# A change to a kernel

A Trainium2 kernel in raw Bass. Each change is traced through the code before it is run; then its result is given, and at the end why.

## The inputs

From the reference program:

~~~python
kernel_name = 'mk_xattn_ffn_d2_seqx_r4_ea1f86'
~~~

The reference program's inputs, by name, type and shape:

~~~text
x: float32 [16, 256, 512]
ctx_2048: float32 [16, 256, 512]
L0_xattn_theta_w: float32 [128, 256]
L0_xattn_theta_b: float32 [128]
L0_xattn_phi_w: float32 [128, 256]
L0_xattn_phi_b: float32 [128]
L0_xattn_g_w: float32 [128, 256]
L0_xattn_g_b: float32 [128]
L0_xattn_ln_gamma: float32 [128, 512]
L0_xattn_ln_beta: float32 [128, 512]
L0_xattn_out_w: float32 [256, 128]
L0_xattn_out_b: float32 [256]
L0_ffn_W_base: float32 [512, 512]
L0_ffn_b_base: float32 [512]
L0_ffn_W_router: float32 [8, 512]
L0_ffn_A_w: float32 [8, 8, 512]
L0_ffn_B_w: float32 [8, 512, 8]
L1_xattn_gamma: float32 []
L1_ffn_router_weight: float32 [512, 64]
L1_ffn_gate_proj: float32 [64, 512, 192]
L1_ffn_up_proj: float32 [64, 512, 192]
L1_ffn_down_proj: float32 [64, 192, 512]
~~~

## The kernel

This version passes the check below. Parts that the changes do not touch are left out, as marked.

~~~python
from contextlib import ExitStack
import numpy as np
import concourse.bass as bass
from concourse import mybir
ALU = mybir.AluOpType
ACT = mybir.ActivationFunctionType
X = mybir.AxisListType.X
F32 = mybir.dt.float32
F32R = mybir.dt.float32r
I32 = mybir.dt.int32
U32 = mybir.dt.uint32
P = 128
EPS = 1e-5
class Step:
    def __init__(self, line, run):
        self.line, self.run, self.waited, self.count = line, run, False, None
class Line:
    def __init__(self, sem):
        self.sem, self.items = sem, []
    def wait(self, *steps):
        for s in steps:
            if s is not None:
                s.waited = True
                self.items.append(("wait", s))
    def do(self, run, *after):
        self.wait(*after)
        self.last = Step(self, run)
        self.items.append(("do", self.last))
        return self.last
    def dma(self, run, done, *after):
        self.wait(*after)
        mark = done.next()
        self.items.append(("dma", (run, done.sem)))
        return mark
    def number(self):
        n = 0
        for kind, s in self.items:
            if kind == "do" and s.waited:
                n += 1
                s.count = n
    def play(self, engine):
        reached = {}
        for kind, s in self.items:
            if kind == "wait":
                sem, count = (s.line.sem, s.count) if isinstance(s, Step) else (s.sem, s.count)
                if reached.get(id(sem), 0) < count:
# ... lines 47 to 54 left out
class Mark:
    def __init__(self, sem, count):
        self.sem, self.count, self.waited = sem, count, True
class Arrivals:
    def __init__(self, sem):
        self.sem, self.count = sem, 0
    def next(self):
        self.count += 16
        return Mark(self.sem, self.count)
class Bank:
    def __init__(self, ap):
        self.ap, self.free = ap, []
class Ring:
    def __init__(self, banks):
        self.banks, self.n = banks, 0
    def take(self):
        self.n += 1
        return self.banks[(self.n - 1) % len(self.banks)]
def build(nc, a, out, slots_dram, dims):
    B, HALF, T, L, NHEAD, DQ, NE, NEXP, CAP, TOPK, NRANK = (
        dims[k] for k in ("B", "HALF", "T", "L", "NHEAD", "DQ", "NE", "NEXP", "CAP", "TOPK", "NRANK"))
    C = T // P
    NR = NE * NRANK
    NF = NR + 1
    ROWS = B * HALF * P
    INNER = dims["INNER"]
    IC = INNER // 2
    ROW = T + 1 + NEXP
    NSLOT = NEXP * CAP
    SCALE = float(DQ) ** -0.5
    SK = 3 * DQ
    SKM = SK + 2
    HPH = NHEAD // HALF
    stack = ExitStack()
    with stack:
        def sem(name):
            return stack.enter_context(nc.semaphore(name))
        def sb(name, shape, dt=F32, on=stack):
            return on.enter_context(nc.sbuf_tensor(name, shape, dt))
        PE, DVE, ACTE, POOL, SP = (Line(sem(n)) for n in ("pe_done", "dve_done", "act_done", "pool_done", "sp_done"))
        def arrivals(name):
            return Arrivals(sem(name))
        psum = [stack.enter_context(nc.psum_tensor(f"bank{i}", [P, 512], F32)) for i in range(8)]
        banks = [Bank(t) for t in psum]
        def mm(bank_ap, lhsT, rhs, start, stop, *after):
            return PE.do(lambda e: e.matmul(bank_ap, lhsT, rhs, start=start, stop=stop), *after)
        def tr(bank_ap, src, ident_ap, *after):
            return PE.do(lambda e: e.transpose(bank_ap, src, ident_ap), *after)
        small = ExitStack()
        stack.enter_context(small)
        ident = sb("ident", [P, P])
        ones = sb("ones", [P, P])
        def A(name, shape, dt=F32):
            return sb(name, shape, dt, small)
# ... lines 109 to 126 left out
        gamma1 = A("gamma1", [P, 1])
        rows = [A(f"row{i}", [P, HALF, ROW]) for i in range(2)]
        fill_row = rows[0]
        weights_in = arrivals("weights_in")
        def load(dst, src):
            return SP.dma(lambda e: e.dma_start(dst, src), weights_in)
        NX = 4
# ... lines 134 to 139 left out
        def load_batch(b):
            xb, cb = x_buf[b % NX], ctx_buf[b % 2]
            mx = SP.dma(lambda e: e.dma_start(xb[:, :, :], a["x"][b].rearrange("(h p) t -> p h t", p=P)),
                        x_in[b % NX], *x_free[b % NX])
            mc = SP.dma(lambda e: e.dma_start(cb[:, :, :], a["ctx"][b].rearrange("(h p) t -> p h t", p=P)),
                        ctx_in[b % 2], *ctx_free[b % 2])
            loaded[b] = (mx, mc)
# ... lines 147 to 159 left out
        load(route_w[:, :, :], a["route_w"].rearrange("(c p) o -> p c o", p=P))
        weights_ready = load(gamma1[:, :], a["gamma1"])
        q_st = [A(f"q_stack{i}", [SKM, NHEAD, T], F32R) for i in range(2)]
        k_st = [A(f"k_stack{i}", [SKM, NHEAD, T], F32R) for i in range(2)]
        v_t = [A(f"v_t{i}", [P, C, NHEAD, 2 * DQ]) for i in range(2)]
        max_col = [A(f"max_col{i}", [P, C, SKM]) for i in range(2)]
        m0 = POOL.do(lambda e: e.memset(ident[:, :], 0.0))
        ident_ok = POOL.do(lambda e: e.affine_select(out=ident[:, :], in_=ident[:, :], compare_op=ALU.not_equal,
                                                     fill=1.0, base=0, pattern=[[-1, P]], channel_multiplier=1), m0)
        ones_ok = POOL.do(lambda e: e.memset(ones[:, :], 1.0))
        mw_ok = POOL.do(lambda e: e.memset(mean_w[:, :], 1.0 / P))
        below_ok = POOL.do(lambda e: e.affine_select(out=below[:, :], in_=ones[:, :], compare_op=ALU.is_gt, fill=0.0,
                                                     base=0, pattern=[[1, P]], channel_multiplier=-1), ones_ok)
# ... lines 173 to 178 left out
        for c in range(2):
            dst = fill_row[:, c, T:T + 1].bitcast(I32)
            fill_ok = POOL.do(lambda e, d=dst, c=c: e.iota(d, pattern=[[0, 1]], base=ROWS + c * P,
                                                           channel_multiplier=1), f0)
        rn = POOL.do(lambda e: e.iota(row_no[:, :], pattern=[[P, 2]], base=0, channel_multiplier=1,
                                      allow_small_or_imprecise_dtypes=True))
        for i in range(2):
            POOL.do(lambda e, t=max_col[i]: e.memset(t[:, :, :], 0.0))
            consts_ok2 = POOL.do(lambda e, t=v_t[i]: e.memset(t[:, :, :, :], 1.0))
            consts_ok = DVE.do(lambda e, t=k_st[i]: e.memset(t[SK:SKM, :, :].bitcast(F32), 1.0))
        slots_filled = arrivals("slots_filled")
        EG = NEXP // 4
        for g in range(4):
            dst = slots_dram[g * EG * CAP:(g + 1) * EG * CAP, :].rearrange("(e c p) w -> p e c w", c=2, p=P)
            for e_ in range(EG):
                d = slots_dram[(g * EG + e_) * CAP:(g * EG + e_ + 1) * CAP, :].rearrange("(c p) w -> p c w", p=P)
                fm = SP.dma(lambda e, d=d: e.dma_start(d, fill_row[:, :, :]), slots_filled, fill_ok, f0)
        spare = out[ROWS:ROWS + CAP, :].rearrange("(c p) t -> p c t", p=P)
# ... lines 197 to 200 left out
        g_sb = A("g_sb", [P, T])
        prob = A("prob", [P, C, T])
        prob_t = A("prob_t", [P, C, T])
        lat = A("lat", [P, T])
        x_t = A("x_t", [P, HALF, C, P])
        x_t4 = A("x_t4", [P, HALF, C, P])
        hi = A("hi", [P, HALF, T], F32R)
        lo = A("lo", [P, HALF, T], F32R)
        row_stat = A("row_stat", [P, HALF, 6])
        row_mv = A("row_mv", [P, HALF, 2])
        row_rstd = A("row_rstd", [P, HALF])
# ... lines 212 to 226 left out
        gate = A("gate", [P, HALF, 2, NE])
        gated = A("gated", [P, HALF, NF])
        gated_t = A("gated_t", [NF, HALF, P])
        p_t = [A(f"p_t{i}", [P, T]) for i in range(4)]
        q_max = [A(f"q_max{i}", [P, C]) for i in range(2)]
        pair_sb = [A(f"pair_sb{i}", [P, T]) for i in range(2)]
        sum_inv = A("sum_inv", [P, C, 2])
        att_q = [A(f"att_q{i}", [P, C, 2, 2 * DQ]) for i in range(2)]
        r_max = A("r_max", [P, HALF])
        r_sum = A("r_sum", [P, HALF])
# ... lines 237 to 244 left out
        over = A("over", [P, HALF, NEXP])
        grid = A("grid", [P, HALF, NEXP])
        slot8 = A("slot8", [P, HALF, TOPK])
        slot_i = [A(f"slot_i{i}", [P, HALF, TOPK], I32) for i in range(2)]
        gated_one = DVE.do(lambda e: e.memset(gated[:, :, :], 1.0))
        seen_ok = DVE.do(lambda e: e.memset(seen[:, :], 0.0))
        for line in (PE, ACTE, DVE, POOL):
            line.wait(weights_ready, consts_ok, consts_ok2, ident_ok, below_ok, mw_ok, rn, gated_one, seen_ok)
        s_ring, st_ring, pv_ring = Ring(banks[0:2]), Ring(banks[2:4]), Ring(banks[4:5])
        prep_ring, side_ring = Ring(banks[5:7]), Ring(banks[7:8])
        last = {}
        g = last.get
        def norm_stats(src, st, m, r, ready):
            for i in range(HALF):
                s = DVE.do(lambda e, i=i: e.bn_stats(st[:, i, :], src[i]), *ready)
                agg = DVE.do(lambda e, i=i: e.bn_aggr(m[:, i, :], st[:, i, :]), s)
            v = POOL.do(lambda e: e.tensor_scalar(r[:, :], m[:, :, 1], EPS, None, ALU.add), agg)
            return POOL.do(lambda e: e.tensor_tensor(r[:, :], r[:, :], neg_half[:, :], ALU.pow), v)
        def norm_apply(src, dst, m, r, *after):
            for i in range(HALF):
                o = DVE.do(lambda e, i=i: e.tensor_scalar(dst[i], src[i], m[:, i, 0:1], r[:, i:i + 1],
                                                          ALU.subtract, ALU.mult), *after)
            return o
        def halves(t):
            return [t[:, i, 0:T] for i in range(HALF)]
        heads_done = []
        ready3 = {}
        k_in = [arrivals(f"k_in{i}") for i in range(2)]
        q_in = [arrivals(f"q_in{i}") for i in range(2)]
        def prepare(b):
            xb, cb = x_buf[b % NX], ctx_buf[b % 2]
            x_ok, c_ok = loaded[b]
            def split_hi(src, src_ok):
                return ACTE.do(lambda e: e.copy(hi[:, :, :], src), src_ok, g("stacked"))
            def stack_rows(dst, part, places, done, *after):
                for n in places:
                    for hq in range(HPH):
                        last["stacked"] = SP.dma(lambda e, n=n, hq=hq: e.dma_start(
                            dst[n * DQ:(n + 1) * DQ, hq:NHEAD:HPH, :].bitcast(F32),
                            part[hq * DQ:(hq + 1) * DQ, :, :].bitcast(F32)),
                            done, g(("s_mm", b - 2)), g(("st_mm", b - 2)), *after)
                return last["stacked"]
            def split_lo(src, h_ok):
                return DVE.do(lambda e: e.tensor_tensor(lo[:, :, :], src, hi[:, :, :].bitcast(F32), ALU.subtract),
                              h_ok, stacked)
            w = norm_stats(halves(xb), row_stat, row_mv, row_rstd, [x_ok])
            yield
            yield
            xn_ok = norm_apply(halves(xb), halves(xn), row_mv, row_rstd, w, g("xn_read"))
            yield
            def project(wt, src, dst, col, rdy):
                bk = prep_ring.take()
                for k in range(HALF):
                    m = mm(bk.ap[:, :], wt[:, k, :], src[:, k, :], k == 0, k == HALF - 1, rdy, *bk.free)
                s = ACTE.do(lambda e: e.activation(dst[:, :], bk.ap[:, :], ACT.Identity, bias=lat_b[:, col:col + 1]),
                            m, g("scores_mm"))
                bk.free = [s]
                return s
# ... lines 303 to 315 left out
            for c in range(C):
                bk = prep_ring.take()
                m = mm(bk.ap[:, :], theta[:, c * P:(c + 1) * P], phi[:, :], True, True, th_ok, phi_ok, *bk.free)
                r = DVE.do(lambda e, bk=bk, c=c: e.tensor_reduce(neg_max[:, c:c + 1], bk.ap[:, :], X, ALU.max), m,
                           g("latent_exp"))
                r = DVE.do(lambda e, c=c: e.tensor_scalar(neg_max[:, c:c + 1], neg_max[:, c:c + 1], -1.0, None,
                                                          ALU.mult), r)
                s = ACTE.do(lambda e, bk=bk, c=c: e.activation(prob[:, c, :], bk.ap[:, :], ACT.Exp,
                                                              bias=neg_max[:, c:c + 1], accum_out=exp_sum[:, c:c + 1]),
                            r, g("prob_tr"), g("exp_sum_read"))
                bk.free = [s]
                if c % 2 or c == 0:
                    yield
            last["scores_mm"], last["latent_exp"] = m, s
            r = DVE.do(lambda e: e.reciprocal(exp_sum[:, :], exp_sum[:, :]), s)
            norm = [DVE.do(lambda e, c=c: e.tensor_scalar(prob[:, c, :], prob[:, c, :], exp_sum[:, c:c + 1],
                                                          None, ALU.mult), r) for c in range(C)]
            last["exp_sum_read"] = norm[-1]
            yield
            for j in range(C):
                bk = prep_ring.take()
                for c in range(C):
                    m = tr(bk.ap[:, c * P:(c + 1) * P], prob[:, c, j * P:(j + 1) * P], ident[:, :], norm[c], *bk.free)
                s = ACTE.do(lambda e, bk=bk, j=j: e.copy(prob_t[:, j, :], bk.ap[:, :]), m, g("lat_mm"))
                bk.free = [s]
                if j % 2:
                    yield
            last["prob_tr"] = m
            bk = prep_ring.take()
            for j in range(C):
                m = mm(bk.ap[:, :], g_sb[:, j * P:(j + 1) * P], prob_t[:, j, :], j == 0, j == C - 1, s, g_ok, *bk.free)
# ... lines 347 to 359 left out
            for j2 in range(C // 2):
                bk = prep_ring.take()
                for j in range(2):
                    for k in range(HALF):
                        m = tr(bk.ap[:, (j * HALF + k) * P:(j * HALF + k + 1) * P],
                               cb[:, k, (2 * j2 + j) * P:(2 * j2 + j + 1) * P], ident[:, :], c_ok, *bk.free)
                for j in range(2):
                    s = ACTE.do(lambda e, bk=bk, j=j, j2=j2: e.activation(
                        v_t[b % 2][:, 2 * j2 + j, :, 0:DQ],
                        bk.ap[:, j * HALF * P:(j + 1) * HALF * P].rearrange("p (h d) -> p h d", d=DQ),
                        ACT.Copy, scale=gamma1[:, 0:1]), m, g(("pv_mm", b - 2)))
                bk.free = [s]
            vt_ok, ctx_tr = s, m
            stacked = g("stacked")
            h_ok = split_hi(cb[:, :, :], c_ok)
            stack_rows(k_st[b % 2], hi, (0, 1), k_in[b % 2], h_ok)
            yield
            k_read = split_lo(cb[:, :, :], h_ok)
            ks_ok = stack_rows(k_st[b % 2], lo, (2,), k_in[b % 2], k_read)
            yield
            bk = prep_ring.take()
# ... lines 381 to 412 left out
            for k in range(HALF):
                bk = prep_ring.take()
                for c in range(C):
                    m = tr(bk.ap[:, c * P:(c + 1) * P], xn[:, k, c * P:(c + 1) * P], ident[:, :], xn_ok, *bk.free)
                t_ok = ACTE.do(lambda e, bk=bk, k=k: e.copy(x_t[:, k, :, :],
                                                           bk.ap[:, :].rearrange("p (c q) -> p c q", c=C)),
                               m, g("ffn_mm"))
                bk.free = [t_ok]
            xn_read = m
            yield
            bk = prep_ring.take()
            W1 = NE + NR
            for k in range(HALF):
# ... lines 426 to 481 left out
            h_ok = split_hi(xn[:, :, :], xn_ok)
            stack_rows(q_st[b % 2], hi, (0, 2), q_in[b % 2], h_ok)
            yield
            last["xn_read"] = q_read = split_lo(xn[:, :, :], h_ok)
            qs_ok = stack_rows(q_st[b % 2], lo, (1,), q_in[b % 2], q_read)
            ready3[b] = (qs_ok, ks_ok, vt_ok, x2)
            yield
        pt_free = [None] * 4
        attended, rows_ok, col_ok = {}, {}, {}
        tails = []
        def score_chunk(H, c):
            b, h = divmod(H, NHEAD)
            qs_ok, ks_ok, _, _ = ready3[b]
            bk = s_ring.take()
            m = mm(bk.ap[:, :], q_st[b % 2][0:SK, h, c * P:(c + 1) * P], k_st[b % 2][0:SK, h, :], True, True,
                   qs_ok, ks_ok, *bk.free)
            last[("s_mm", b)] = m
            r = DVE.do(lambda e: e.tensor_reduce(q_max[H % 2][:, c:c + 1], bk.ap[:, :], X, ALU.max), m)
            bk.free = [r]
            if c == C - 1:
                mc = max_col[H % 2]
                m1 = DVE.do(lambda e: e.tensor_scalar(mc[:, :, SK].bitcast(F32R), q_max[H % 2][:, :], -1.0, None,
                                                      ALU.mult), r, g(("mc_tr", H % 2)))
                col_ok[H] = DVE.do(lambda e: e.scalar_tensor_tensor(out=mc[:, :, SK + 1], in0=q_max[H % 2][:, :],
                                                                    scalar=-1.0, in1=mc[:, :, SK], op0=ALU.mult,
                                                                    op1=ALU.subtract), m1)
        def max_rows(H):
            b, h = divmod(H, NHEAD)
            mc = max_col[H % 2]
            bk = side_ring.take()
            for c in range(C):
                m = tr(bk.ap[0:SKM, c * P:(c + 1) * P], mc[:, c, :], ident[:, :], col_ok[H], *bk.free)
            last[("mc_tr", H % 2)] = m
            s = ACTE.do(lambda e: e.copy(q_st[b % 2][SK:SKM, h, :], bk.ap[SK:SKM, :]), m, g(("st_mm", b - 2)))
            bk.free = [s]
            rows_ok[H] = s
        pv_bank = {}
        def key_chunk(H, j):
            b, h = divmod(H, NHEAD)
            bk = st_ring.take()
            m = mm(bk.ap[:, :], k_st[b % 2][0:SKM, h, j * P:(j + 1) * P], q_st[b % 2][0:SKM, h, :], True, True,
                   rows_ok[H], *bk.free)
            last[("st_mm", b)] = m
            slot = (H * C + j) % 4
            s = ACTE.do(lambda e: e.activation(p_t[slot][:, :], bk.ap[:, :], ACT.Exp, scale=SCALE), m, pt_free[slot])
            bk.free = [s]
            return H, j, slot, s
        def weighted(H, j, slot, s):
            b, h = divmod(H, NHEAD)
            if j == 0 and h % 2 == 0:
                pv_bank[H // 2] = pv_ring.take()
            pv = pv_bank[H // 2]
            base = 2 * DQ * (h % 2)
            m = mm(pv.ap[base:base + 2 * DQ, :], v_t[b % 2][:, j, h, :], p_t[slot][:, :], j == 0, j == C - 1, s,
                   ready3[b][2], *(pv.free if j == 0 and h % 2 == 0 else []))
            pt_free[slot] = m
            last[("pv_mm", b)] = m
            if j == C - 1:
                heads_done.append(H)
            if j == C - 1 and h % 2 == 1:
                pair = H // 2
                cp = ACTE.do(lambda e: e.copy(pair_sb[pair % 2][:, :], pv.ap[:, :]), m, g(("pair_tr", pair - 2)))
                pv.free = [cp]
                tails.append(finish_pair(pair, cp))
        def finish_pair(pair, cp):
            b, h = divmod(2 * pair, NHEAD)
            half, n = h // HPH, pair % 2
            bk = side_ring.take()
            for c in range(C):
                m = tr(bk.ap[:, c * P:(c + 1) * P], pair_sb[n][:, c * P:(c + 1) * P], ident[:, :], cp, *bk.free)
            last[("pair_tr", pair)] = m
            turned = bk.ap[:, :].rearrange("p (c i s d) -> p c i s d", c=C, i=2, s=2)
            r = DVE.do(lambda e: e.reciprocal(sum_inv[:, :, :], turned[:, :, :, 1, 0]), m)
            for c in range(C):
                o = DVE.do(lambda e, c=c: e.tensor_tensor(
                    att_q[half][:, c, n, :].rearrange("p (i d) -> p i d", i=2), turned[:, c, :, 0, :],
                    sum_inv[:, c, :].unsqueeze(2).to_broadcast([P, 2, DQ]), ALU.mult), r, g(("att_tr", half)))
            bk.free = [o]
            yield
            if n == 1:
                bk = side_ring.take()
                for c in range(C):
                    m = tr(bk.ap[:, c * P:(c + 1) * P], att_q[half][:, c, :, :].rearrange("p n w -> p (n w)"),
                           ident[:, :], o, *bk.free)
                last[("att_tr", half)] = m
                xb = x_buf[b % NX]
                x3 = DVE.do(lambda e: e.tensor_tensor(xb[:, half, :], bk.ap[:, :], xb[:, half, :], ALU.add), m,
                            ready3[b][3])
                bk.free = [x3]
                attended[(b, half)] = x3
            yield
# ... lines 573 to 663 left out
        def piece(gen):
            try:
                next(gen)
                return True
            except StopIteration:
                return False
        def run_all(gen):
            while piece(gen):
                pass
        AHEAD = 2
        SLOTS = NHEAD * C
        load_batch(1)
        run_all(prepare(0))
        for H in range(AHEAD):
# ... lines 678 to 680 left out
        preparing = prepare(1)
        preparing_batch = 1
        dispatching = None
        pending = None
        for n in range(B * SLOTS):
            b, s = divmod(n, SLOTS)
            H, j = divmod(n, C)
            if s == 8 and b + 2 < B:
                load_batch(b + 2)
            if s == SLOTS - AHEAD * C and preparing_batch == b + 1:
                run_all(preparing)
            now = key_chunk(H, j)
            for _ in range(2 if n % 4 == 0 else 1):
                if not piece(preparing) and preparing_batch + 1 < B and preparing_batch + 1 in loaded:
                    preparing_batch += 1
                    preparing = prepare(preparing_batch)
            if H + AHEAD < B * NHEAD:
                score_chunk(H + AHEAD, j)
            if tails and not piece(tails[0]):
                tails.pop(0)
            if pending is not None:
                weighted(*pending)
            pending = now
            if j == 2 and H + 1 < B * NHEAD:
                max_rows(H + 1)
            if s == 5 and b >= 1:
                if dispatching is not None:
                    run_all(dispatching)
                dispatching = dispatch(b - 1)
            if dispatching is not None:
                piece(dispatching)
        weighted(*pending)
        for tail in tails:
            run_all(tail)
        if dispatching is not None:
            run_all(dispatching)
        run_all(dispatch(B - 1))
        end_a = [PE.last, ACTE.last, DVE.last]
        sent_all = [m for m in sent_mark if m is not None]
        small.close()
        NB = 6
        W = lambda name, shape, dt=F32: sb(name, shape, dt)
        gu = [W(f"gate_up{i}", [P, C, 2 * INNER]) for i in range(NB)]
        dn = [W(f"down{i}", [IC, 2, T]) for i in range(NB)]
        xe = [W(f"x_slots{i}", [P, 2, ROW]) for i in range(NB)]
        xet = [W(f"x_slots_t{i}", [P, C, P]) for i in range(3)]
        act_g = [W(f"silu{i}", [P, INNER]) for i in range(2)]
        hid = [W(f"hidden{i}", [P, INNER]) for i in range(2)]
        hid_t = [W(f"hidden_t{i}", [IC, 2, P]) for i in range(2)]
        ye = [W(f"y_slots{i}", [P, 2, T]) for i in range(2)]
        e_in = [arrivals(f"expert_in{i}") for i in range(NB)]
        added = [arrivals(f"added{i}") for i in range(2)]
        xt_ring, gu_ring, ht_ring, y_ring = (Ring(banks[2 * i:2 * i + 2]) for i in range(4))
        e_mark, y_mark, added_mark = {}, {}, [None, None]
        xslot_read, gu_read, dn_read = {}, {}, {}
        SP.wait(*end_a, *sent_all, *[m for m in out_marks if m])
        def load_expert(e_):
            i = e_ % NB
            src = slots_dram[e_ * CAP:(e_ + 1) * CAP, :].rearrange("(c p) w -> p c w", p=P)
            SP.dma(lambda e: e.dma_start(gu[i][:, :, :], a["gate_up"][e_]), e_in[i], gu_read.get(e_ - NB))
            SP.dma(lambda e: e.dma_start(dn[i][:, :, :], a["down"][e_]), e_in[i], dn_read.get(e_ - NB))
            e_mark[e_] = SP.dma(lambda e: e.dma_start(xe[i][:, :, :], src), e_in[i], xslot_read.get(e_ - NB),
                                y_mark.get(e_ - NB))
        st = {}
        def turn(u):
            e_, s = divmod(u, 2)
            i = e_ % NB
            bk = xt_ring.take()
            for c in range(C):
                m = tr(bk.ap[:, c * P:(c + 1) * P], xe[i][:, s, c * P:(c + 1) * P], ident[:, :], e_mark[e_], *bk.free)
            o = DVE.do(lambda e: e.tensor_copy(xet[u % 3][:, :, :], bk.ap[:, :].rearrange("p (c q) -> p c q", c=C)), m,
                       st.get(("gu_mm", u - 3)))
            bk.free = [o]
            st[("xt", u)] = o
        def up(u):
            e_, s = divmod(u, 2)
            i = e_ % NB
            bk = gu_ring.take()
            for c in range(C):
                m = mm(bk.ap[:, 0:2 * INNER], xet[u % 3][:, c, :], gu[i][:, c, :], c == 0, c == C - 1, st[("xt", u)],
                       *bk.free)
            st[("gu_mm", u)] = gu_read[e_] = m
            o = ACTE.do(lambda e: e.activation(act_g[u % 2][:, :], bk.ap[:, 0:INNER], ACT.Silu), m,
                        st.get(("hid", u - 2)))
            h = DVE.do(lambda e: e.tensor_tensor(hid[u % 2][:, :], bk.ap[:, INNER:2 * INNER], act_g[u % 2][:, :],
                                                 ALU.mult), o, st.get(("hid_tr", u - 2)))
            bk.free = [h]
            st[("hid", u)] = h
        def turn_hidden(u):
            bk = ht_ring.take()
            for n in range(2):
                m = tr(bk.ap[0:IC, n * P:(n + 1) * P], hid[u % 2][:, n * IC:(n + 1) * IC], ident[:, :], st[("hid", u)],
                       *bk.free)
            st[("hid_tr", u)] = m
            o = ACTE.do(lambda e: e.copy(hid_t[u % 2][:, :, :], bk.ap[0:IC, 0:2 * P].rearrange("p (n q) -> p n q", n=2)),
                        m, st.get(("y_mm", u - 2)))
            bk.free = [o]
            st[("ht", u)] = o
        def down(u):
            e_, s = divmod(u, 2)
            i = e_ % NB
            bk = y_ring.take()
            for n in range(2):
                m = mm(bk.ap[:, :], hid_t[u % 2][:, n, :], dn[i][:, n, :], n == 0, n == 1, st[("ht", u)], *bk.free)
            st[("y_mm", u)] = dn_read[e_] = m
            o = ACTE.do(lambda e: e.activation(ye[e_ % 2][:, s, :], bk.ap[:, :], ACT.Copy,
                                               scale=xe[i][:, s, T + 1 + e_:T + 2 + e_]), m, added_mark[e_ % 2])
            bk.free = [o]
            st[("y", u)] = xslot_read[e_] = o
            if s == 1:
                prev = y_mark.get(e_ - 1)
                for q in range(2):
                    y_mark[e_] = POOL.dma(lambda e, q=q: e.indirect_dma_start(
                        out=out, out_offset=bass.IndirectOffsetOnAxis(ap=xe[i][:, q, T:T + 1].bitcast(U32), axis=0),
                        in_=ye[e_ % 2][:, q, :], in_offset=None, compute_op=ALU.add),
                        added[e_ % 2], o, st[("y", u - 1)], prev, e_mark[e_])
                added_mark[e_ % 2] = y_mark[e_]
        U = 2 * NEXP
        for e_ in range(min(NB - 2, NEXP)):
            load_expert(e_)
        for line in (DVE, ACTE, PE, POOL):
            line.wait(*end_a)
        for line in (DVE, ACTE):
            line.wait(*sent_all)
        for t in range(-3, U):
            if t >= 0 and t % 2 == 0 and t // 2 + NB - 2 < NEXP:
                load_expert(t // 2 + NB - 2)
            if 0 <= t + 3 < U:
                turn(t + 3)
            if 0 <= t + 2 < U:
                up(t + 2)
            if 0 <= t + 1 < U:
                turn_hidden(t + 1)
            if t >= 0:
                down(t)
        SP.wait(*[m for m in added_mark if m], *[m for m in out_marks if m], fill_mark, *sent_all)
        lines = (("tensor", PE), ("vector", DVE), ("scalar", ACTE), ("gpsimd", POOL), ("sync", SP))
        for _, line in lines:
            line.number()
        block = stack.enter_context(nc.Block())
        @block.tensor
        def _(e):
            PE.play(e)
        @block.vector
        def _(e):
            DVE.play(e)
        @block.scalar
        def _(e):
            ACTE.play(e)
        @block.gpsimd
        def _(e):
            POOL.play(e)
        @block.sync
        def _(e):
            SP.play(e)
def kernel(x, ctx_2048, L0_xattn_theta_w, L0_xattn_theta_b, L0_xattn_phi_w, L0_xattn_phi_b, L0_xattn_g_w,
# ... lines 837 to 842 left out
    B, rows, T = x.shape
    HALF = rows // P
    NE, NRANK, _ = L0_ffn_A_w.shape
    NEXP, D, INNER = L1_ffn_gate_proj.shape
    dims = dict(B=B, HALF=HALF, T=T, L=L0_xattn_theta_w.shape[0], NHEAD=8, DQ=rows // 8, NE=NE, NRANK=NRANK,
                NEXP=NEXP, CAP=2 * (2 * 512 * 8) // NEXP, TOPK=8, INNER=INNER, LORA_SCALE=16.0 / NRANK)
    CAP = dims["CAP"]
# ... lines 850 to 868 left out
    aps = {k[3:]: nc.dram_tensor(k, v.shape, mybir.dt.from_np(v.dtype), kind="ExternalInput").ap()
           for k, v in arrays.items()}
    out = nc.dram_tensor("out_rows", (B * rows + CAP, T), F32, kind="ExternalOutput").ap()
    slots = nc.dram_tensor("slot_rows", (NEXP * CAP, T + 1 + NEXP), F32, kind="Internal").ap()
# ... lines 873 to 876 left out
~~~

## The check

Each version is built for the chip and then run in the instruction-level simulator with its race detector on. The run must end, and the outputs must be finite and agree with the reference within bounds. A version can fail by a data race, a semaphore race, a deadlock, NaN or inf, wrong values, a read of memory that it has not written, or a refusal by the build. The simulator fills memory that was never written with NaN and refuses most reads of bytes that still belong to an earlier tile.

## Change 1, to the kernel above

~~~diff
--- before.py
+++ after.py
@@ -161,7 +161,9 @@
         weights_ready = load(gamma1[:, :], a["gamma1"])
         q_st = [A(f"q_stack{i}", [SKM, NHEAD, T], F32R) for i in range(2)]
         k_st = [A(f"k_stack{i}", [SKM, NHEAD, T], F32R) for i in range(2)]
-        v_t = [A(f"v_t{i}", [P, C, NHEAD, 2 * DQ]) for i in range(2)]
+        VW = 3 * DQ
+        v_t = [A(f"v_t{i}", [P, C, NHEAD, VW], F32R) for i in range(2)]
+        fold = A("fold", [VW, 2 * DQ])
         max_col = [A(f"max_col{i}", [P, C, SKM]) for i in range(2)]
         m0 = POOL.do(lambda e: e.memset(ident[:, :], 0.0))
         ident_ok = POOL.do(lambda e: e.affine_select(out=ident[:, :], in_=ident[:, :], compare_op=ALU.not_equal,
@@ -184,8 +186,12 @@
                                       allow_small_or_imprecise_dtypes=True))
         for i in range(2):
             POOL.do(lambda e, t=max_col[i]: e.memset(t[:, :, :], 0.0))
-            consts_ok2 = POOL.do(lambda e, t=v_t[i]: e.memset(t[:, :, :, :], 1.0))
+            consts_ok2 = POOL.do(lambda e, t=v_t[i]: e.memset(t[:, :, :, :].bitcast(F32), 1.0))
             consts_ok = DVE.do(lambda e, t=k_st[i]: e.memset(t[SK:SKM, :, :].bitcast(F32), 1.0))
+        fz = DVE.do(lambda e: e.memset(fold[:, :], 0.0))
+        f1 = DVE.do(lambda e: e.tensor_copy(fold[0:DQ, 0:DQ], ident[0:DQ, 0:DQ]), fz, ident_ok)
+        f2 = DVE.do(lambda e: e.tensor_copy(fold[DQ:2 * DQ, 0:DQ], ident[0:DQ, 0:DQ]), fz, ident_ok)
+        fold_ok = DVE.do(lambda e: e.tensor_copy(fold[2 * DQ:3 * DQ, DQ:2 * DQ], ident[0:DQ, 0:DQ]), fz, ident_ok)
         slots_filled = arrivals("slots_filled")
         EG = NEXP // 4
         for g in range(4):
@@ -202,10 +208,9 @@
         prob = A("prob", [P, C, T])
         prob_t = A("prob_t", [P, C, T])
         lat = A("lat", [P, T])
-        x_t = A("x_t", [P, HALF, C, P])
         x_t4 = A("x_t4", [P, HALF, C, P])
-        hi = A("hi", [P, HALF, T], F32R)
-        lo = A("lo", [P, HALF, T], F32R)
+        hi, lo = prob[:, 0:HALF, :].bitcast(F32R), prob[:, HALF:2 * HALF, :].bitcast(F32R)
+        x_t = prob_t[:, 0:HALF, :].rearrange("p k (c q) -> p k c q", c=C)
         row_stat = A("row_stat", [P, HALF, 6])
         row_mv = A("row_mv", [P, HALF, 2])
         row_rstd = A("row_rstd", [P, HALF])
@@ -227,10 +232,12 @@
         gate = A("gate", [P, HALF, 2, NE])
         gated = A("gated", [P, HALF, NF])
         gated_t = A("gated_t", [NF, HALF, P])
-        p_t = [A(f"p_t{i}", [P, T]) for i in range(4)]
+        p_all = [A(f"p_all{i}", [P, T]) for i in range(2)]
+        p_hi = [A(f"p_hi{i}", [P, T], F32R) for i in range(2)]
+        p_lo = [A(f"p_lo{i}", [P, T], F32R) for i in range(2)]
         q_max = [A(f"q_max{i}", [P, C]) for i in range(2)]
-        pair_sb = [A(f"pair_sb{i}", [P, T]) for i in range(2)]
-        sum_inv = A("sum_inv", [P, C, 2])
+        head_sb = [A(f"head_sb{i}", [VW, T]) for i in range(2)]
+        sum_inv = A("sum_inv", [P, 2, C])
         att_q = [A(f"att_q{i}", [P, C, 2, 2 * DQ]) for i in range(2)]
         r_max = A("r_max", [P, HALF])
         r_sum = A("r_sum", [P, HALF])
@@ -249,7 +256,7 @@
         gated_one = DVE.do(lambda e: e.memset(gated[:, :, :], 1.0))
         seen_ok = DVE.do(lambda e: e.memset(seen[:, :], 0.0))
         for line in (PE, ACTE, DVE, POOL):
-            line.wait(weights_ready, consts_ok, consts_ok2, ident_ok, below_ok, mw_ok, rn, gated_one, seen_ok)
+            line.wait(weights_ready, consts_ok, consts_ok2, fold_ok, f1, f2, ident_ok, below_ok, mw_ok, rn, gated_one, seen_ok)
         s_ring, st_ring, pv_ring = Ring(banks[0:2]), Ring(banks[2:4]), Ring(banks[4:5])
         prep_ring, side_ring = Ring(banks[5:7]), Ring(banks[7:8])
         last = {}
@@ -275,17 +282,17 @@
             xb, cb = x_buf[b % NX], ctx_buf[b % 2]
             x_ok, c_ok = loaded[b]
             def split_hi(src, src_ok):
-                return ACTE.do(lambda e: e.copy(hi[:, :, :], src), src_ok, g("stacked"))
+                return ACTE.do(lambda e: e.copy(hi, src), src_ok, g("stacked"), g("prob_tr"))
             def stack_rows(dst, part, places, done, *after):
                 for n in places:
                     for hq in range(HPH):
                         last["stacked"] = SP.dma(lambda e, n=n, hq=hq: e.dma_start(
                             dst[n * DQ:(n + 1) * DQ, hq:NHEAD:HPH, :].bitcast(F32),
-                            part[hq * DQ:(hq + 1) * DQ, :, :].bitcast(F32)),
+                            part[hq * DQ:(hq + 1) * DQ].bitcast(F32)),
                             done, g(("s_mm", b - 2)), g(("st_mm", b - 2)), *after)
                 return last["stacked"]
             def split_lo(src, h_ok):
-                return DVE.do(lambda e: e.tensor_tensor(lo[:, :, :], src, hi[:, :, :].bitcast(F32), ALU.subtract),
+                return DVE.do(lambda e: e.tensor_tensor(lo, src, hi.bitcast(F32), ALU.subtract),
                               h_ok, stacked)
             w = norm_stats(halves(xb), row_stat, row_mv, row_rstd, [x_ok])
             yield
@@ -322,7 +329,7 @@
                                                           ALU.mult), r)
                 s = ACTE.do(lambda e, bk=bk, c=c: e.activation(prob[:, c, :], bk.ap[:, :], ACT.Exp,
                                                               bias=neg_max[:, c:c + 1], accum_out=exp_sum[:, c:c + 1]),
-                            r, g("prob_tr"), g("exp_sum_read"))
+                            r, g("prob_tr"), g("exp_sum_read"), g("stacked"))
                 bk.free = [s]
                 if c % 2 or c == 0:
                     yield
@@ -336,7 +343,7 @@
                 bk = prep_ring.take()
                 for c in range(C):
                     m = tr(bk.ap[:, c * P:(c + 1) * P], prob[:, c, j * P:(j + 1) * P], ident[:, :], norm[c], *bk.free)
-                s = ACTE.do(lambda e, bk=bk, j=j: e.copy(prob_t[:, j, :], bk.ap[:, :]), m, g("lat_mm"))
+                s = ACTE.do(lambda e, bk=bk, j=j: e.copy(prob_t[:, j, :], bk.ap[:, :]), m, g("lat_mm"), g("ffn_mm"))
                 bk.free = [s]
                 if j % 2:
                     yield
@@ -363,12 +370,15 @@
                     for k in range(HALF):
                         m = tr(bk.ap[:, (j * HALF + k) * P:(j * HALF + k + 1) * P],
                                cb[:, k, (2 * j2 + j) * P:(2 * j2 + j + 1) * P], ident[:, :], c_ok, *bk.free)
-                for j in range(2):
-                    s = ACTE.do(lambda e, bk=bk, j=j, j2=j2: e.activation(
-                        v_t[b % 2][:, 2 * j2 + j, :, 0:DQ],
-                        bk.ap[:, j * HALF * P:(j + 1) * HALF * P].rearrange("p (h d) -> p h d", d=DQ),
-                        ACT.Copy, scale=gamma1[:, 0:1]), m, g(("pv_mm", b - 2)))
+                src = bk.ap[:, :].rearrange("p (j h d) -> p j h d", j=2, d=DQ)
+                vj = v_t[b % 2][:, 2 * j2:2 * j2 + 2]
+                s = ACTE.do(lambda e, src=src, vj=vj: e.activation(vj[:, :, :, 0:DQ], src, ACT.Copy,
+                                                                  scale=gamma1[:, 0:1]), m, g(("pv_mm", b - 2)))
+                s = DVE.do(lambda e, src=src, vj=vj: e.scalar_tensor_tensor(
+                    out=vj[:, :, :, DQ:2 * DQ], in0=src, scalar=gamma1[:, 0:1],
+                    in1=vj[:, :, :, 0:DQ].bitcast(F32), op0=ALU.mult, op1=ALU.subtract), s)
                 bk.free = [s]
+                yield
             vt_ok, ctx_tr = s, m
             stacked = g("stacked")
             h_ok = split_hi(cb[:, :, :], c_ok)
@@ -416,7 +426,7 @@
                     m = tr(bk.ap[:, c * P:(c + 1) * P], xn[:, k, c * P:(c + 1) * P], ident[:, :], xn_ok, *bk.free)
                 t_ok = ACTE.do(lambda e, bk=bk, k=k: e.copy(x_t[:, k, :, :],
                                                            bk.ap[:, :].rearrange("p (c q) -> p c q", c=C)),
-                               m, g("ffn_mm"))
+                               m, g("ffn_mm"), g("lat_mm"))
                 bk.free = [t_ok]
             xn_read = m
             yield
@@ -486,7 +496,7 @@
             qs_ok = stack_rows(q_st[b % 2], lo, (1,), q_in[b % 2], q_read)
             ready3[b] = (qs_ok, ks_ok, vt_ok, x2)
             yield
-        pt_free = [None] * 4
+        all_free, hi_free, lo_free = [None] * 2, [None] * 2, [None] * 2
         attended, rows_ok, col_ok = {}, {}, {}
         tails = []
         def score_chunk(H, c):
@@ -522,40 +532,54 @@
             m = mm(bk.ap[:, :], k_st[b % 2][0:SKM, h, j * P:(j + 1) * P], q_st[b % 2][0:SKM, h, :], True, True,
                    rows_ok[H], *bk.free)
             last[("st_mm", b)] = m
-            slot = (H * C + j) % 4
-            s = ACTE.do(lambda e: e.activation(p_t[slot][:, :], bk.ap[:, :], ACT.Exp, scale=SCALE), m, pt_free[slot])
-            bk.free = [s]
-            return H, j, slot, s
-        def weighted(H, j, slot, s):
+            n = (H * C + j) % 2
+            sa = ACTE.do(lambda e: e.activation(p_all[n][:, :], bk.ap[:, :], ACT.Exp, scale=SCALE), m, all_free[n])
+            sh = ACTE.do(lambda e: e.activation(p_hi[n][:, :], bk.ap[:, :], ACT.Exp, scale=SCALE), hi_free[n])
+            bk.free = [sh]
+            line = POOL if n else DVE
+            sl = line.do(lambda e: e.tensor_tensor(p_lo[n][:, :], p_all[n][:, :], p_hi[n][:, :].bitcast(F32),
+                                                   ALU.subtract), sa, sh, lo_free[n])
+            all_free[n] = sl
+            return H, j, n, sh, sl
+        def weighted_hi(H, j, n, sh, sl):
             b, h = divmod(H, NHEAD)
-            if j == 0 and h % 2 == 0:
-                pv_bank[H // 2] = pv_ring.take()
-            pv = pv_bank[H // 2]
-            base = 2 * DQ * (h % 2)
-            m = mm(pv.ap[base:base + 2 * DQ, :], v_t[b % 2][:, j, h, :], p_t[slot][:, :], j == 0, j == C - 1, s,
-                   ready3[b][2], *(pv.free if j == 0 and h % 2 == 0 else []))
-            pt_free[slot] = m
+            if j == 0:
+                pv_bank[H] = pv_ring.take()
+            pv = pv_bank[H]
+            m = mm(pv.ap[0:VW, :], v_t[b % 2][:, j, h, :], p_hi[n][:, :], j == 0, False, sh, ready3[b][2],
+                   *(pv.free if j == 0 else []))
+            hi_free[n] = m
+        def weighted_lo(H, j, n, sh, sl):
+            b, h = divmod(H, NHEAD)
+            pv = pv_bank[H]
+            m = mm(pv.ap[0:VW, :], v_t[b % 2][:, j, h, :], p_lo[n][:, :], False, j == C - 1, sl)
+            lo_free[n] = m
             last[("pv_mm", b)] = m
             if j == C - 1:
                 heads_done.append(H)
-            if j == C - 1 and h % 2 == 1:
-                pair = H // 2
-                cp = ACTE.do(lambda e: e.copy(pair_sb[pair % 2][:, :], pv.ap[:, :]), m, g(("pair_tr", pair - 2)))
+                cp = ACTE.do(lambda e: e.copy(head_sb[H % 2][:, :], pv.ap[0:VW, :]), m, g(("fold_mm", H - 2)))
                 pv.free = [cp]
-                tails.append(finish_pair(pair, cp))
-        def finish_pair(pair, cp):
+                head_copied[H] = cp
+                if h % 2 == 1:
+                    tails.append(finish_pair(H // 2, head_copied[H - 1], cp))
+        head_copied = {}
+        def finish_pair(pair, *copied):
             b, h = divmod(2 * pair, NHEAD)
             half, n = h // HPH, pair % 2
             bk = side_ring.take()
-            for c in range(C):
-                m = tr(bk.ap[:, c * P:(c + 1) * P], pair_sb[n][:, c * P:(c + 1) * P], ident[:, :], cp, *bk.free)
-            last[("pair_tr", pair)] = m
-            turned = bk.ap[:, :].rearrange("p (c i s d) -> p c i s d", c=C, i=2, s=2)
-            r = DVE.do(lambda e: e.reciprocal(sum_inv[:, :, :], turned[:, :, :, 1, 0]), m)
-            for c in range(C):
-                o = DVE.do(lambda e, c=c: e.tensor_tensor(
-                    att_q[half][:, c, n, :].rearrange("p (i d) -> p i d", i=2), turned[:, c, :, 0, :],
-                    sum_inv[:, c, :].unsqueeze(2).to_broadcast([P, 2, DQ]), ALU.mult), r, g(("att_tr", half)))
+            W2 = 2 * DQ
+            for i in range(2):
+                for c in range(C):
+                    at = (i * C + c) * W2
+                    m = mm(bk.ap[:, at:at + W2], head_sb[i][:, c * P:(c + 1) * P], fold[:, :], True, True, copied[i],
+                           *bk.free)
+                last[("fold_mm", 2 * pair + i)] = m
+            turned = bk.ap[:, :].rearrange("p (i c w) -> p i c w", i=2, c=C)
+            r = DVE.do(lambda e: e.reciprocal(sum_inv[:, :, :], turned[:, :, :, DQ]), m)
+            for i in range(2):
+                o = DVE.do(lambda e, i=i: e.tensor_tensor(
+                    att_q[half][:, :, n, i * DQ:(i + 1) * DQ], turned[:, i, :, 0:DQ],
+                    sum_inv[:, i, :].unsqueeze(2).to_broadcast([P, C, DQ]), ALU.mult), r, g(("att_tr", half)))
             bk.free = [o]
             yield
             if n == 1:
@@ -681,7 +705,7 @@
         preparing = prepare(1)
         preparing_batch = 1
         dispatching = None
-        pending = None
+        pending = []
         for n in range(B * SLOTS):
             b, s = divmod(n, SLOTS)
             H, j = divmod(n, C)
@@ -689,6 +713,8 @@
                 load_batch(b + 2)
             if s == SLOTS - AHEAD * C and preparing_batch == b + 1:
                 run_all(preparing)
+            if len(pending) == 2:
+                weighted_lo(*pending.pop())
             now = key_chunk(H, j)
             for _ in range(2 if n % 4 == 0 else 1):
                 if not piece(preparing) and preparing_batch + 1 < B and preparing_batch + 1 in loaded:
@@ -698,9 +724,9 @@
                 score_chunk(H + AHEAD, j)
             if tails and not piece(tails[0]):
                 tails.pop(0)
-            if pending is not None:
-                weighted(*pending)
-            pending = now
+            if pending:
+                weighted_hi(*pending[0])
+            pending.insert(0, now)
             if j == 2 and H + 1 < B * NHEAD:
                 max_rows(H + 1)
             if s == 5 and b >= 1:
@@ -709,7 +735,9 @@
                 dispatching = dispatch(b - 1)
             if dispatching is not None:
                 piece(dispatching)
-        weighted(*pending)
+        weighted_hi(*pending[0])
+        weighted_lo(*pending.pop())
+        weighted_lo(*pending.pop())
         for tail in tails:
             run_all(tail)
         if dispatching is not None:
@@ -718,15 +746,17 @@
         end_a = [PE.last, ACTE.last, DVE.last]
         sent_all = [m for m in sent_mark if m is not None]
         small.close()
-        NB = 6
+        NB = 5
         W = lambda name, shape, dt=F32: sb(name, shape, dt)
         gu = [W(f"gate_up{i}", [P, C, 2 * INNER]) for i in range(NB)]
         dn = [W(f"down{i}", [IC, 2, T]) for i in range(NB)]
         xe = [W(f"x_slots{i}", [P, 2, ROW]) for i in range(NB)]
-        xet = [W(f"x_slots_t{i}", [P, C, P]) for i in range(3)]
+        gu_hi, gu_lo = ([W(f"gate_up_{part}{i}", [P, C, 2 * INNER], F32R) for i in range(2)] for part in ("hi", "lo"))
+        dn_hi, dn_lo = ([W(f"down_{part}{i}", [IC, 2, T], F32R) for i in range(2)] for part in ("hi", "lo"))
+        xt_hi, xt_lo = ([W(f"x_slots_t_{part}{i}", [P, C, P], F32R) for i in range(3)] for part in ("hi", "lo"))
         act_g = [W(f"silu{i}", [P, INNER]) for i in range(2)]
         hid = [W(f"hidden{i}", [P, INNER]) for i in range(2)]
-        hid_t = [W(f"hidden_t{i}", [IC, 2, P]) for i in range(2)]
+        ht_hi, ht_lo = ([W(f"hidden_t_{part}{i}", [IC, 2, P], F32R) for i in range(2)] for part in ("hi", "lo"))
         ye = [W(f"y_slots{i}", [P, 2, T]) for i in range(2)]
         e_in = [arrivals(f"expert_in{i}") for i in range(NB)]
         added = [arrivals(f"added{i}") for i in range(2)]
@@ -748,18 +778,34 @@
             bk = xt_ring.take()
             for c in range(C):
                 m = tr(bk.ap[:, c * P:(c + 1) * P], xe[i][:, s, c * P:(c + 1) * P], ident[:, :], e_mark[e_], *bk.free)
-            o = DVE.do(lambda e: e.tensor_copy(xet[u % 3][:, :, :], bk.ap[:, :].rearrange("p (c q) -> p c q", c=C)), m,
-                       st.get(("gu_mm", u - 3)))
-            bk.free = [o]
-            st[("xt", u)] = o
+            st[("xt", u)] = split(bk, bk.ap[:, :].rearrange("p (c q) -> p c q", c=C), xt_hi[u % 3][:, :, :],
+                                  xt_lo[u % 3][:, :, :], m, st.get(("gu_mm", u - 3)))
+        def split(bk, src, hi_, lo_, m, free):
+            h = ACTE.do(lambda e: e.copy(hi_, src), m, free)
+            l = DVE.do(lambda e: e.tensor_tensor(lo_, src, hi_.bitcast(F32), ALU.subtract), h)
+            bk.free = [l]
+            return l
+        def split_gate_up(e_):
+            i, w = e_ % NB, e_ % 2
+            h = ACTE.do(lambda e: e.copy(gu_hi[w][:, :, :], gu[i][:, :, :]), e_mark[e_], gu_mm.get(e_ - 2))
+            gu_read[e_] = gu_ok[e_] = DVE.do(lambda e: e.tensor_tensor(
+                gu_lo[w][:, :, :], gu[i][:, :, :], gu_hi[w][:, :, :].bitcast(F32), ALU.subtract), h)
+        def split_down(e_):
+            i, w = e_ % NB, e_ % 2
+            h = DVE.do(lambda e: e.tensor_copy(dn_hi[w][:, :, :], dn[i][:, :, :]), e_mark[e_], dn_mm.get(e_ - 2))
+            dn_read[e_] = dn_ok[e_] = POOL.do(lambda e: e.tensor_tensor(
+                dn_lo[w][:, :, :], dn[i][:, :, :], dn_hi[w][:, :, :].bitcast(F32), ALU.subtract), h)
+        gu_ok, dn_ok, gu_mm, dn_mm = {}, {}, {}, {}
         def up(u):
             e_, s = divmod(u, 2)
             i = e_ % NB
             bk = gu_ring.take()
-            for c in range(C):
-                m = mm(bk.ap[:, 0:2 * INNER], xet[u % 3][:, c, :], gu[i][:, c, :], c == 0, c == C - 1, st[("xt", u)],
-                       *bk.free)
-            st[("gu_mm", u)] = gu_read[e_] = m
+            w = e_ % 2
+            pairs = [(x_, w_, c) for c in range(C) for x_, w_ in ((xt_hi, gu_hi), (xt_hi, gu_lo), (xt_lo, gu_hi))]
+            for n, (x_, w_, c) in enumerate(pairs):
+                m = mm(bk.ap[:, 0:2 * INNER], x_[u % 3][:, c, :], w_[w][:, c, :], n == 0, n == len(pairs) - 1,
+                       st[("xt", u)], gu_ok[e_], *bk.free)
+            st[("gu_mm", u)] = gu_mm[e_] = m
             o = ACTE.do(lambda e: e.activation(act_g[u % 2][:, :], bk.ap[:, 0:INNER], ACT.Silu), m,
                         st.get(("hid", u - 2)))
             h = DVE.do(lambda e: e.tensor_tensor(hid[u % 2][:, :], bk.ap[:, INNER:2 * INNER], act_g[u % 2][:, :],
@@ -772,17 +818,18 @@
                 m = tr(bk.ap[0:IC, n * P:(n + 1) * P], hid[u % 2][:, n * IC:(n + 1) * IC], ident[:, :], st[("hid", u)],
                        *bk.free)
             st[("hid_tr", u)] = m
-            o = ACTE.do(lambda e: e.copy(hid_t[u % 2][:, :, :], bk.ap[0:IC, 0:2 * P].rearrange("p (n q) -> p n q", n=2)),
-                        m, st.get(("y_mm", u - 2)))
-            bk.free = [o]
-            st[("ht", u)] = o
+            st[("ht", u)] = split(bk, bk.ap[0:IC, 0:2 * P].rearrange("p (n q) -> p n q", n=2), ht_hi[u % 2][:, :, :],
+                                  ht_lo[u % 2][:, :, :], m, st.get(("y_mm", u - 2)))
         def down(u):
             e_, s = divmod(u, 2)
             i = e_ % NB
             bk = y_ring.take()
-            for n in range(2):
-                m = mm(bk.ap[:, :], hid_t[u % 2][:, n, :], dn[i][:, n, :], n == 0, n == 1, st[("ht", u)], *bk.free)
-            st[("y_mm", u)] = dn_read[e_] = m
+            w = e_ % 2
+            pairs = [(h_, w_, c) for c in range(2) for h_, w_ in ((ht_hi, dn_hi), (ht_hi, dn_lo), (ht_lo, dn_hi))]
+            for n, (h_, w_, c) in enumerate(pairs):
+                m = mm(bk.ap[:, :], h_[u % 2][:, c, :], w_[w][:, c, :], n == 0, n == len(pairs) - 1, st[("ht", u)],
+                       dn_ok[e_], *bk.free)
+            st[("y_mm", u)] = dn_mm[e_] = m
             o = ACTE.do(lambda e: e.activation(ye[e_ % 2][:, s, :], bk.ap[:, :], ACT.Copy,
                                                scale=xe[i][:, s, T + 1 + e_:T + 2 + e_]), m, added_mark[e_ % 2])
             bk.free = [o]
@@ -802,6 +849,7 @@
             line.wait(*end_a)
         for line in (DVE, ACTE):
             line.wait(*sent_all)
+        split_gate_up(0)
         for t in range(-3, U):
             if t >= 0 and t % 2 == 0 and t // 2 + NB - 2 < NEXP:
                 load_expert(t // 2 + NB - 2)
@@ -809,10 +857,14 @@
                 turn(t + 3)
             if 0 <= t + 2 < U:
                 up(t + 2)
+            if t % 2 == 1 and (t + 5) // 2 < NEXP:
+                split_gate_up((t + 5) // 2)
             if 0 <= t + 1 < U:
                 turn_hidden(t + 1)
             if t >= 0:
                 down(t)
+            if t % 2 == 1 and (t + 3) // 2 < NEXP:
+                split_down((t + 3) // 2)
         SP.wait(*[m for m in added_mark if m], *[m for m in out_marks if m], fill_mark, *sent_all)
         lines = (("tensor", PE), ("vector", DVE), ("scalar", ACTE), ("gpsimd", POOL), ("sync", SP))
         for _, line in lines:
~~~

### Trace

1. The hunks, in order.
- `v_t` becomes [128, 4, 8, 96] F32R; `fold` [96, 64] is new, with three ident copies.
- `hi`, `lo` become views of `prob`, and `x_t` of `prob_t`; waits on `prob_tr`, `stacked`, `ffn_mm`, `lat_mm` are added.
- `p_t` (4) becomes `p_all`, `p_hi`, `p_lo` (2 each). `pair_sb` becomes `head_sb` [96, 512]; `sum_inv` is reordered.
- `v_t` is filled by ACT (hi) and DVE (lo), with a new `yield` per `j2`.
- `weighted` splits into `weighted_hi` and `weighted_lo`; `finish_pair` folds by matmul; `pending` becomes a list.
- The expert phase has `NB` 5, hi/lo copies, `split`, `split_gate_up`, `split_down`, three-product matmuls and new loop calls.

2. Space. With T=512, C=4, DQ=32: `v_t` +8192 B, `fold` +256, `x_t`/`hi`/`lo` −12288, the p buffers +4096, others equal; net +256 B. The first-phase total cannot be formed because declarations are left out. In the expert phase `bk.ap[:, 0:2 * INNER]` bounds INNER at 256. Then 5×(8192+4096+4616)=84520, weight splits 32768+16384, `xt` 12288, silu and hidden 4096, `ht` 4096, `ye` 8192: 162344 B plus ident and ones, far below the roughly 208 KiB which the Trainium skill gives as usable.

3. Does `prob` as hi/lo race? Within one prepare, exp and norm write `prob`, PE transposes read it, and `last["prob_tr"] = m` follows. `split_hi` waits `g("stacked"), g("prob_tr")`, so hi waits for those reads. `lo` is written after `h_ok`, hence after them too. In the xn round `split_hi` waits the k-side lo DMA mark; that DMA waited `k_read`, so DVE's read of hi is also over. The next batch's exp waits `g("stacked")`, the final q mark, whose count totals every DMA on that semaphore. The k marks were already met by the xn `split_hi`. Every reuse is covered.

4. Does `x_t` inside `prob_t` race? The `x_t` copy waits `g("ffn_mm"), g("lat_mm")`, and the `prob_t` copy waits the same pair. The assignments to these keys are in left-out lines, but each key already guarded its own buffer, so the crossed waits name the right readers.

5. `v_t` fill. ACT writes 0:32 after `m` and `pv_mm` of b−2. DVE writes 32:64 after that `s`, and `bk.free=[s]` then covers both PSUM readers in sequence, so ACT and DVE never share the bank at once. Columns 64:96 keep the 1.0. The DVE instruction has one PSUM tensor (`src`) and one SBUF tensor (`vj`), within the one-PSUM-input limit. `vt_ok` is the last DVE step.
Is `pv_mm` final when the b−2 wait is recorded? The loop may start prepare(2) at n=24. Formerly the last pv matmul of batch 0 was emitted at the end of iteration 32; now `weighted_lo` for 31 is emitted at the start of iteration 33, before the pieces. Pieces at 32 miss it and pieces at 33 see it, in both versions. The added yields only delay later pieces. No new exposure.

6. `fold`. After the zero fill `fz`, rows 0:32 and 32:64 hold identity in columns 0:32, rows 64:96 in columns 32:64. Starts 0, 32 and 64 are quadrant starts, and each copy has one SBUF input. PE, ACTE, DVE and POOL wait `fold_ok, f1, f2`. The result is column d = hi+lo value, column 32 = the sum.

7. `key_chunk`. `sa` waits `m` and `all_free[n]`. `sh` follows on ACT, a strict FIFO, so the wait for `m` already passed. `p_hi` readers: the PE one by `hi_free`, the earlier `sl` by `all_free`, waited just before by `sa`. `sl` waits `sa, sh, lo_free[n]`; parity fixes the engine, and POOL touches SBUF only. Emission at iteration 2: `weighted_lo(0)`, `key_chunk(2)`, `weighted_hi(1)`. So `lo_free[0]` and `hi_free[0]` (set at iteration 1) exist when chunk 2 reads them.

8. The single pv bank. At n=5: lo(3) with stop, its copy sets `pv.free=[cp]`, then hi(4) with `j == 0` takes the bank and waits `cp`. Groups never interleave, so `first_mm` of one head cannot clear another's bits. `mm(pv.ap[0:VW, :]` writes 96 partitions, and 0:96 is read. At the end: hi(last), lo(last−1), lo(last), all one head, and stop falls on the last.
Sums: (v_hi+v_lo)(p_hi+p_lo) is complete, and the ones columns give Σp.

9. `finish_pair`. Eight outputs of 64 columns fill exactly 512; each is a single start-and-stop matmul on disjoint columns. Can `head_sb` be overwritten early? Head H is copied at iteration 4H+5 waiting `fold_mm` H−2. For H=2 (iteration 13), pair 0 was appended at iteration 9 and its fold emitted there. For H=3, iteration 17, likewise earlier. `turned[:, i, :, 0:DQ]` and `att_q[half][:, :, n, i*DQ:...]` are both [128, 4, 32].
When is `attended` set? The last lo of a batch is emitted at s=1, pieces run at s=1 and s=2, so x3 exists at s=2, before dispatch starts at s=5. The body of dispatch is left out.

10. Phase change. `end_a` lacks POOL, yet the last `sl` steps are awaited by PE lo matmuls, which precede `PE.last`. POOL's first new write, `dn_lo`, waits a DVE step that waited `sent_all` and `e_mark`. Output DMAs from old buffers are awaited by SP before any load, and the first ACT and DVE writes of the splits need `e_mark`.

11. Expert loop, by hand. Loads 0, 1, 2 come first; `split_gate_up(0)` sits after the line waits. t=−3: turn(0), gate split 1, down split 0. t=−2: up(0). t=−1: up(1), then gate split 2 into slot 0, waiting `gu_mm[0]` from up(1); down split 1. t=0: load 3, up(2), down(0) with `dn_ok[0]`. t=1: up(3), gate split 3 (loaded at t=0), down(1), then down split 2 waiting `dn_mm[0]`. t=4: load 5 reuses slot 0 and waits `gu_read[0]`, `dn_read[0]`, `xslot_read[0]`, `y_mark[0]`, all set. t=127 requests expert 66, which the guard refuses. Every lookup finds an emitted step.

12. Hazards there. `gu_read` is the DVE step that waited ACT's read; `dn_read` is the POOL step after DVE's. Rewriting `gu_hi` waits PE, and PE waited `gu_ok`, so DVE's old read is done too. `split` reads one PSUM bank on ACT then DVE, ordered by `h`, and `bk.free=[l]`. Three products omit lo·lo, near fp32 level.

13. Could a cycle form? Each new wait names a step or mark created earlier in emission, and queues run in that order, so none of the printed waits closes a cycle.

14. Weighing. No fault was found. The riskiest new access is the next batch's exp into `prob` while the q-stack DMAs still read it as hi/lo; `g("prob_tr"), g("exp_sum_read"), g("stacked")` closes it. Residual doubt: first-phase space with +256 B, F32R output on POOL, and left-out uses of the aliased buffers. A pass is forecast.

Verdict before the run: it passes the check (chance of passing: 80 in 100).

### Result

The version passed the check.

## Why change 1 passed

A near version failed with a data race:

~~~text
RaceCondition: Single-core race (core 0)
WRITE(p_lo0) without proper synchronization with prior op READ(p_lo0) which is PE instruction #98, but this WRITE is only synchronized with PE instructions through #93.
Prior Instruction I-196 :  PE Matmult out=[dt.float32@bank4_set:[[512, 96], [1, 512]]] in=[dt.float32r@p_lo0_set:[[512, 128], [1, 512]], dt.float32r@v_t0_set:[[3072, 128], [1, 96]]] start_tensor_calc=False stop_tensor_calc=False tile_size=(128, 128) tile_position=(0, 0)  update:S[pe_done]++1
[cut]
~~~

From that version to this one:

~~~diff
--- before.py
+++ after.py
@@ -714,4 +714,6 @@
             if s == SLOTS - AHEAD * C and preparing_batch == b + 1:
                 run_all(preparing)
+            if len(pending) == 2:
+                weighted_lo(*pending.pop())
             now = key_chunk(H, j)
             for _ in range(2 if n % 4 == 0 else 1):
@@ -725,6 +727,4 @@
             if pending:
                 weighted_hi(*pending[0])
-            if len(pending) == 2:
-                weighted_lo(*pending.pop())
             pending.insert(0, now)
             if j == 2 and H + 1 < B * NHEAD:
@@ -786,9 +786,11 @@
             bk.free = [l]
             return l
-        def split_weights(e_):
+        def split_gate_up(e_):
             i, w = e_ % NB, e_ % 2
             h = ACTE.do(lambda e: e.copy(gu_hi[w][:, :, :], gu[i][:, :, :]), e_mark[e_], gu_mm.get(e_ - 2))
             gu_read[e_] = gu_ok[e_] = DVE.do(lambda e: e.tensor_tensor(
                 gu_lo[w][:, :, :], gu[i][:, :, :], gu_hi[w][:, :, :].bitcast(F32), ALU.subtract), h)
+        def split_down(e_):
+            i, w = e_ % NB, e_ % 2
             h = DVE.do(lambda e: e.tensor_copy(dn_hi[w][:, :, :], dn[i][:, :, :]), e_mark[e_], dn_mm.get(e_ - 2))
             dn_read[e_] = dn_ok[e_] = POOL.do(lambda e: e.tensor_tensor(
@@ -848,18 +850,20 @@
         for line in (DVE, ACTE):
             line.wait(*sent_all)
-        split_weights(0)
+        split_gate_up(0)
         for t in range(-3, U):
             if t >= 0 and t % 2 == 0 and t // 2 + NB - 2 < NEXP:
                 load_expert(t // 2 + NB - 2)
-            if t % 2 == 1 and (t + 5) // 2 < NEXP:
-                split_weights((t + 5) // 2)
             if 0 <= t + 3 < U:
                 turn(t + 3)
             if 0 <= t + 2 < U:
                 up(t + 2)
+            if t % 2 == 1 and (t + 5) // 2 < NEXP:
+                split_gate_up((t + 5) // 2)
             if 0 <= t + 1 < U:
                 turn_hidden(t + 1)
             if t >= 0:
                 down(t)
+            if t % 2 == 1 and (t + 3) // 2 < NEXP:
+                split_down((t + 3) // 2)
         SP.wait(*[m for m in added_mark if m], *[m for m in out_marks if m], fill_mark, *sent_all)
         lines = (("tensor", PE), ("vector", DVE), ("scalar", ACTE), ("gpsimd", POOL), ("sync", SP))
~~~

The place most easily broken is the reuse of `p_lo` with two slots. `key_chunk` overwrites `p_lo[n]` after waiting for `sa`, `sh` and `lo_free[n]`; of these only `lo_free[n]` names the slot's last reader, and its value is fetched when the instruction is emitted. That slot's last reader is the `weighted_lo` matmul two chunks earlier, so that call must be emitted first. The line that keeps it right is `weighted_lo(*pending.pop())`, placed before `now = key_chunk(H, j)`. At n=2 it emits chunk 0's read and sets `lo_free[0]`; then chunk 2's subtract waits on it.

In the near version the same two lines stood after `weighted_hi(*pending[0])`. At n=2, `lo_free[0]` was still `None`; at n=4 it named chunk 0's read, while chunk 2's read came later in emission. The message shows this: `WRITE(p_lo0)` against `READ(p_lo0)`, PE instruction #98, with synchronization only through #93. The prior Matmult has `v_t0_set` as its other operand and writes bank4, with start and stop both False, which fits a lo matmul of an even chunk. The write is likely the DVE subtract of the chunk two later; the message does not name its instruction.

The deciding rule, that a wait covers only a step already emitted and recorded, comes from the code. The message confirms the missing wait.

The trace in hindsight. The forecast was right. Step 7 decided it for the fault that the message reports (the diff also reorders the expert splits, which step 11 traced and the message does not mention): it ran iteration 2 as `weighted_lo(0)`, `key_chunk(2)`, `weighted_hi(1)` and found `lo_free[0]` set in time, which is the order the near version lacked. The recounted totals (+256 B, 162344 B with INNER at its bound of 256, iterations 13 and 17, expert 66) agree with the code. Step 14 ranked the `prob` aliasing as riskiest; its waits do hold, yet the near failure lay in `p_lo`. Step 4 rested on left-out assignments of `ffn_mm` and `lat_mm`, and step 9 on the unseen dispatch body. The result settles, for the check, the doubts about first-phase space, F32R output on POOL and the aliased buffers in unseen lines. Behaviour on a chip: not run.

To carry over. When a software-pipelined loop delays a buffer's reader while the writer looks up its wait in a table at emission, check by hand for the first reuse that the reader is emitted before the writer that recycles the slot.
